# A change to a kernel

A Trainium2 kernel in Tile. Each change is traced through the code before it is run; then its result is given, and at the end why.

## The inputs

The reference program's inputs, by name, type and shape:

~~~text
x: float32 [32, 64, 256]
ctx_2048: float32 [32, 64, 256]
mask_1xSxS2_ff0: float32 [1, 64, 64]
L0_attn_Wq: float32 [256, 256]
L0_attn_Wk: float32 [256, 128]
L0_attn_Wv: float32 [256, 128]
L0_attn_Wo: float32 [256, 256]
L0_attn_lam_q1: float32 [8]
L0_attn_lam_k1: float32 [8]
L0_attn_lam_q2: float32 [8]
L0_attn_lam_k2: float32 [8]
L0_attn_g: float32 [16]
L0_xattn_W: float32 [64, 64]
L0_ffn_select_weight: float32 [8, 256, 8]
L0_ffn_select_mean_diff: float32 [8, 256]
L0_ffn_imp_center: float32 [8]
L0_ffn_imp_slope: float32 [8]
L0_ffn_lora_update: float32 [8, 256, 8]
L0_ffn_lora_degen: float32 [8, 256, 8]
L0_ffn_bias_w: float32 [8, 256]
L0_ffn_debias_w: float32 [8, 256]
L1_attn_A_log: float32 [32]
L1_attn_D: float32 [32]
L1_attn_B_w: float32 [64, 256]
L1_attn_B_b: float32 [64]
L1_attn_C_w: float32 [64, 256]
L1_attn_C_b: float32 [64]
L1_attn_dt_w: float32 [32, 256]
L1_attn_dt_b: float32 [32]
L1_attn_out_w: float32 [256, 256]
L1_attn_out_b: float32 [256]
L1_xattn_Wq: float32 [256, 2048]
L1_xattn_bq: float32 [2048]
L1_xattn_Wk: float32 [256, 512]
L1_xattn_bk: float32 [512]
L1_xattn_Wv: float32 [256, 512]
L1_xattn_bv: float32 [512]
L1_xattn_Wo: float32 [2048, 256]
L1_xattn_qn_w: float32 [128]
L1_xattn_kn_w: float32 [128]
L1_ffn_Wg: float32 [8, 256, 256]
L1_ffn_Wu: float32 [8, 256, 256]
L1_ffn_Wd: float32 [8, 256, 256]
L1_ffn_Ga: float32 [2, 256, 64]
L1_ffn_Gb: float32 [2, 64, 256]
L1_ffn_Ua: float32 [2, 256, 64]
L1_ffn_Ub: float32 [2, 64, 256]
L1_ffn_Da: float32 [2, 256, 64]
L1_ffn_Db: float32 [2, 64, 256]
L1_ffn_Wr: float32 [256, 8]
L1_ffn_temperature: float32 [1]
~~~

## The kernel

This version passes the check below. Parts that the changes do not touch are left out, as marked.

~~~python
import math
from contextlib import ExitStack
import numpy as np
import concourse.bass as bass
import concourse.tile as tile
from concourse import mybir
from concourse._compat import with_exitstack
F32 = mybir.dt.float32
F32R = mybir.dt.float32r
BF16 = mybir.dt.bfloat16
AF = mybir.ActivationFunctionType
ALU = mybir.AluOpType
AX = mybir.AxisListType
PSUM = bass.MemoryType.PSUM
P = 128
NT = 16
E = 256
FMAX = float(np.finfo(np.float32).max)
LN_EPS = 1e-5
RMS_EPS = 1e-6
LAMBDA_INIT = 0.8 - 0.6 * math.exp(-0.3 * 12)
SELU_L = 1.0507009873554804934193349852946
SELU_A = 1.6732632423543772848170429916717
ZC = 1.0 / math.e
ZL = 0.5 - math.log(4.0 / 3.0)
ZU = 0.5
def shape_constants():
# ... lines 28 to 37 left out
    for n, t in (("rotc", c8), ("rots", s8)):
        full = np.concatenate([np.tile(t * sc, (1, 32)), np.tile(t, (1, 16))], 1)
# ... lines 40 to 61 left out
    c["desc8"] = np.tile(np.arange(8, 0, -1, dtype=f), (P, 1))
    c["hsel"] = np.tile((np.arange(32)[None, :] == np.arange(4)[:, None]).astype(f).reshape(1, 128), (P, 1))
    return c
CONST_COLS = {k: v.shape[1] for k, v in shape_constants().items()}
CONST_OFF = {}
# ... lines 67 to 70 left out
CONST_N = _o
def const_array():
    return np.concatenate(list(shape_constants().values()), 1)
def f32(ap):
    return ap.bitcast(F32)
class Ctx:
    pass
class Banks:
    def __init__(self, k, st, name, **bufs):
        self.pool = st.enter_context(k.tc.tile_pool(name=name, bufs=1, space=PSUM, reuse_waits="tile"))
        self.bufs = bufs
    def tile(self, shape, dt, tag, name):
        return self.pool.tile(shape, dt, tag=tag, name=name, bufs=self.bufs[tag])
def bcast(ap, axis, n):
    a = ap.unsqueeze(axis)
    s = list(a.shape)
    s[axis] = n
    return a.broadcast_to(s)
def mm3(nc, ps, terms):
    ops = []
    for lh, ll, rh, rl in terms:
        ops += [(lh, rh), (lh, rl), (ll, rh)]
    n = len(ops)
    for i, (l, r) in enumerate(ops):
        nc.tensor.matmul(ps, lhsT=l, rhs=r, start=i == 0, stop=i == n - 1)
def mm1(nc, ps, terms):
    n = len(terms)
    for i, (l, r) in enumerate(terms):
        nc.tensor.matmul(ps, lhsT=l, rhs=r, start=i == 0, stop=i == n - 1)
def const_tile(k, pool, name, dtype=F32):
    nc = k.nc
    n = CONST_COLS[name]
    t = pool.tile([P, n], F32, name=f"c_{name}")
    nc.sync.dma_start(t, k.a["consts"][:, CONST_OFF[name] : CONST_OFF[name] + n])
    if dtype is F32:
        return t
    r = pool.tile([P, n], F32R, name=f"r_{name}")
    nc.vector.tensor_copy(r, t)
    return r
def split_weight(k, pool, src, name, eng=None):
    nc = k.nc
    hi = pool.tile(list(src.shape), F32R, name=f"{name}_hi")
    lo = pool.tile(list(src.shape), F32R, name=f"{name}_lo")
    nc.scalar.copy(hi, src)
    (eng or nc.gpsimd).tensor_tensor(lo, src, f32(hi), ALU.subtract)
    return hi, lo
def stage(k, shape, name):
    return k.stage.tile(shape, F32, tag="stage", name=name)
def bcast_row(k, pool, ap1d, n, name):
    t = pool.tile([P, n], F32, name=name)
    k.nc.sync.dma_start(t, ap1d.partition_broadcast(P))
    return t
def layernorm(k, pool, t, bufs=8, tag="xn"):
    nc = k.nc
    xt = k.x[:, t, :]
    st = pool.tile([P, 6], F32, tag="ln_st", name="ln_st", bufs=3)
    mv = pool.tile([P, 2], F32, tag="ln_mv", name="ln_mv", bufs=3)
    rs = pool.tile([P, 2], F32, tag="ln_rs", name="ln_rs", bufs=3)
    nc.vector.bn_stats(st, xt)
    nc.vector.bn_aggr(mv, st)
    nc.scalar.activation(rs[:, 0:1], mv[:, 1:2], AF.Ln, bias=k.ln_eps)
    nc.scalar.activation(rs[:, 1:2], rs[:, 0:1], AF.Exp, scale=-0.5)
    xn = pool.tile([P, E], F32, tag=tag, name=tag, bufs=bufs)
    nc.vector.tensor_scalar(xn, xt, mv[:, 0:1], rs[:, 1:2], ALU.subtract, ALU.mult)
    return xn
def transpose2(k, xn):
    nc = k.nc
    ps = k.ps.tile([P, 2, P], F32, tag="b1", name="xT_ps")
    for c in range(2):
        nc.tensor.transpose(ps[:, c, :], xn[:, c * P : (c + 1) * P], k.ident)
    return ps
def split_psum(k, pool, ps, shape, tag, bufs=3):
    nc = k.nc
    hi = pool.tile(shape, F32R, tag=f"{tag}h", name=f"{tag}h", bufs=bufs)
    lo = pool.tile(shape, F32R, tag=f"{tag}l", name=f"{tag}l", bufs=bufs)
    nc.scalar.copy(hi, ps)
    nc.vector.tensor_tensor(lo, ps, f32(hi), ALU.subtract)
    return hi, lo
def idle(n):
    for _ in range(n):
        yield
def drive(makers, every, ahead=None):
    todo, active, step = list(makers), [], 0
    while todo or active:
        if todo and step % every == 0:
            active.append(todo.pop(0)())
        step += 1
        for g in list(active):
            try:
                next(g)
            except StopIteration:
                active.remove(g)
        if ahead is not None:
            next(ahead, None)
    if ahead is not None:
        for _ in ahead:
            pass
def load_x(k, ts):
    xin = k.a["x"].rearrange("(t b) s e -> t (b s) e", b=2)
    for t in ts:
        k.nc.sync.dma_start(k.x[:, t, :], xin[t])
def l0_attn(k, ahead=None):
    nc, a = k.nc, k.a
    with ExitStack() as st:
        cp = st.enter_context(k.tc.tile_pool(name="a_c", bufs=1, reuse_waits="tile"))
        wp = st.enter_context(k.tc.tile_pool(name="a_w", bufs=3, reuse_waits="tile"))
        k.ps = Banks(k, st, "a_p", b1=2, s=2, p=2, av=1)
        wqkv = cp.tile([P, 2, 512], F32, name="wqkv")
# ... lines 179 to 185 left out
        cap = const_tile(k, cp, "cap")
        load_x(k, range(2, NT))
        wo = cp.tile([P, 2, E], F32, name="wo0")
        nc.sync.dma_start(wo, a["L0_attn_Wo"].rearrange("(c p) n -> p c n", p=P))
        gcol = cp.tile([P, 1], F32, name="gcol")
# ... lines 191 to 194 left out
        pr = cp.tile([P, 2, 8], F32, name="lam_pr")
        nc.vector.tensor_tensor(pr[:, 0, :], lq[0], lq[1], ALU.mult)
        nc.vector.tensor_tensor(pr[:, 1, :], lq[2], lq[3], ALU.mult)
        ls = cp.tile([P, 2], F32, name="lam_s")
        nc.vector.tensor_reduce(ls, pr, AX.X, ALU.add)
        nc.scalar.activation(ls, ls, AF.Exp)
        nlam = cp.tile([P, 1], F32, name="nlam")
# ... lines 202 to 204 left out
        for i in range(4):
            v = cp.tile([P, 2, 8, 34], F32, name=f"vbd{i}")
# ... lines 207 to 210 left out
        def tile_gen(t):
# ... lines 212 to 216 left out
            qkv = k.ps.tile([P, 512], F32, tag="b1", name="qkv")
# ... lines 218 to 225 left out
            t1 = wp.tile([P, 384], F32, tag="a_t1", name="a_t1")
            t2 = wp.tile([P, 384], F32, tag="a_t2", name="a_t2")
# ... lines 228 to 233 left out
            qk = wp.tile([P, 384], F32, tag="a_qk", name="a_qk")
# ... lines 235 to 242 left out
            tps = k.ps.tile([P, 3, P], F32, tag="b1", name="qkT_ps")
            for j in range(3):
                nc.tensor.transpose(tps[:, j, :], qk[:, j * P : j * P + P], k.ident)
            qT = wp.tile([P, 2, 2, 64], F32, tag="a_qT", name="a_qT")
            kT = wp.tile([P, P], F32, tag="a_kT", name="a_kT")
# ... lines 248 to 250 left out
            for b in range(2):
                kbd = wp.tile([P, 16, 64], F32, tag="a_kbd", name="a_kbd", bufs=3)
# ... lines 253 to 259 left out
            def scores(b):
                s1 = wp.tile([P, 16, 64], F32, tag="a_s1", name="a_s1", bufs=3)
                for n in range(2):
                    hs = slice(8 * n, 8 * n + 8)
                    sps = k.ps.tile([P, 8, 64], F32, tag="s", name="a_s")
                    nc.tensor.matmul(
                        sps, lhsT=qT[:, b].rearrange("p j s -> p (j s)"), rhs=kbds[b][:, hs, :], start=True, stop=True
                    )
                    nc.vector.scalar_tensor_tensor(s1[:, hs, :], sps, -FMAX, bcast(cap, 1, 8), ALU.max, ALU.min)
                mx = wp.tile([P, 16], F32, tag="a_mx", name="a_mx", bufs=3)
                nc.vector.tensor_reduce(mx, s1, AX.X, ALU.max)
                nc.gpsimd.tensor_tensor(s1, s1, bcast(mx, 2, 64), ALU.subtract)
                nc.scalar.activation(s1, s1, AF.Exp)
                s1s[b] = s1
            def values(b):
                s1 = s1s[b]
                pT = wp.tile([P, 8, P], F32, tag="a_pTs", name="a_pTs")
                for n in range(2):
                    pps = k.ps.tile([P, 4, P], F32, tag="p", name="a_pT")
                    for m in range(4):
                        i = 8 * n + 2 * m
                        nc.tensor.transpose(pps[:, m, :], s1[:, i : i + 2, :].rearrange("p i s -> p (i s)"), k.ident)
                    nc.scalar.copy(pT[:, 4 * n : 4 * n + 4, :], pps)
                for m in range(8):
                    for j in range(2):
                        nc.tensor.matmul(
                            av[64 * b : 64 * b + 64, j, 34 * m : 34 * m + 34],
                            lhsT=pT[:, m, 64 * j : 64 * j + 64],
                            rhs=vbd[:, b, m, :],
                            start=True,
                            stop=True,
                        )
# ... lines 292 to 294 left out
            av = k.ps.tile([P, 2, 512], F32, tag="av", name="a_av")
# ... lines 296 to 298 left out
            avv = av[:, :, 0:272].rearrange("p j (i d) -> p j i d", d=17)
            rc = wp.tile([P, 2, 16], F32, tag="a_rc", name="a_rc")
            nc.vector.reciprocal(rc, avv[:, :, :, 16])
            nc.vector.tensor_scalar(rc[:, 1, :], rc[:, 1, :], nlam, None, ALU.mult)
            o0 = wp.tile([P, 16, 16], F32, tag="a_o0", name="a_o0")
            o1 = wp.tile([P, 16, 16], F32, tag="a_o1", name="a_o1")
            nc.vector.tensor_tensor(o0, avv[:, 0, :, 0:16], bcast(rc[:, 0, :], 2, 16), ALU.mult)
            nc.vector.tensor_tensor(o1, avv[:, 1, :, 0:16], bcast(rc[:, 1, :], 2, 16), ALU.mult)
            nc.gpsimd.tensor_tensor(o0, o0, o1, ALU.add)
            nc.scalar.activation(o1, o0, AF.Square)
            ss = wp.tile([P, 16], F32, tag="a_ss", name="a_ss")
            nc.vector.tensor_reduce(ss, o1, AX.X, ALU.add)
            nc.scalar.activation(ss, ss, AF.Ln, bias=k.rms_eps, scale=1.0 / 16)
            nc.scalar.activation(ss, ss, AF.Exp, scale=-0.5)
            nc.gpsimd.tensor_tensor(o0, o0, bcast(ss, 2, 16), ALU.mult)
            yield
            ops = transpose2(k, o0.rearrange("p i d -> p (i d)"))
            oT = wp.tile([P, 2, P], F32, tag="a_oT", name="a_oT")
            nc.scalar.copy(oT, ops)
            yield
            yps = k.ps.tile([P, E], F32, tag="b1", name="a_y")
            mm1(nc, yps, [(oT[:, c, :], wo[:, c, :]) for c in range(2)])
            nc.vector.tensor_tensor(k.x[:, t, :], k.x[:, t, :], yps, ALU.add)
        drive([lambda t=t: tile_gen(t) for t in range(NT)], 1, ahead)
def xattn0_setup(k, cp):
    nc, a = k.nc, k.a
    c = k.xc = Ctx()
    c.kops, c.vops, c.zs = [], [], []
    yield from idle(4)
    for i in range(3):
        kop = cp.tile([P, 4, 4, E], F32R, name=f"kop{i}")
        for g in range(4):
            nc.gpsimd.memset(f32(kop[:, g]), 0.0)
            yield
        for h in range(4):
            nc.gpsimd.memset(f32(kop[32 * h : 32 * h + 32, :, h, :]), 1.0)
            yield
        c.kops.append(kop)
    for i in range(2):
        v = cp.tile([P, 2, 2, 4, 2, 32], F32, name=f"vop{i}")
        nc.gpsimd.memset(v, 0.0)
        for j in range(2):
            nc.gpsimd.memset(v[:, :, :, :, j, 16 + j : 17 + j], 1.0)
        c.vops.append(v)
        yield
        z = cp.tile([P, 2, 16, 32], BF16, name=f"zm{i}")
        nc.gpsimd.memset(z, 0.0)
        c.zs.append(z)
        yield
    c.selx = const_tile(k, cp, "selx", F32R)
    c.idb = cp.tile([P, P], BF16, name="x_idb")
    nc.vector.tensor_copy(c.idb, k.ident)
    c.bsel = const_tile(k, cp, "bsel")
    yield
    w64 = cp.tile([64, 64], F32, name="w64")
    nc.sync.dma_start(w64, a["L0_xattn_W"])
    wsp = cp.tile([64, 4, 32], F32, name="wsp")
    nc.gpsimd.memset(wsp, 0.0)
    nc.vector.tensor_copy(wsp[:, :, 0:16], w64.rearrange("o (g c) -> o g c", c=16))
    wps = k.ps.tile([P, 64], F32, tag="b1", name="x_wps")
    nc.tensor.transpose(wps, wsp.rearrange("o g c -> o (g c)"), k.ident[0:64, 0:64])
    c.wT = cp.tile([P, 64], F32, name="x_wT")
    nc.vector.tensor_copy(c.wT, wps)
def l0_xattn(k, ahead=None):
    nc, a = k.nc, k.a
    ctx = a["ctx_2048"]
    c_ = k.xc
    with ExitStack() as st:
        wp = st.enter_context(k.tc.tile_pool(name="x_w", bufs=2, reuse_waits="tile"))
        k.ps = Banks(k, st, "x_p", s=5, b1=2, y=1)
        dp = st.enter_context(k.tc.tile_pool(name="x_d", bufs=1, space=bass.MemoryType.DRAM))
        def tile_gen(t):
            craw = wp.tile([P, E], F32, tag="x_craw", name="x_craw", bufs=5)
            nc.sync.dma_start(craw, ctx[2 * t : 2 * t + 2].rearrange("b c n -> (b c) n"))
            xn = layernorm(k, wp, t)
            yield from idle(8)
            ch = wp.tile([P, E], F32R, tag="x_ch", name="x_ch")
            cl = wp.tile([P, E], F32R, tag="x_cl", name="x_cl")
            nc.scalar.copy(ch, craw)
            nc.gpsimd.tensor_tensor(cl, craw, f32(ch), ALU.subtract)
            scr = dp.tile([16, 3, 8, E], F32, tag="x_scr", name="x_scr", bufs=3)
            for r, src in enumerate((ch, cl, ch)):
                nc.sync.dma_start(scr[:, r], f32(src))
            xs = wp.tile([P, 2, E], F32R, tag="x_xs", name="x_xs", bufs=4)
# ... lines 383 to 393 left out
            qop = wp.tile([P, 4, E], F32R, tag="x_qop", name="x_qop", bufs=3)
            for gg in range(2):
                yield
                qp = k.ps.tile([P, 2, E], F32, tag="b1", name="x_q")
# ... lines 398 to 403 left out
            mneg = wp.tile([P, 2, 16], F32, tag="x_mneg", name="x_mneg")
            for g in range(4):
                for qc in range(2):
                    for n in range(2):
                        sps = k.ps.tile([P, 2, E], F32, tag="s", name="x_s")
# ... lines 409 to 419 left out
            mr = wp.tile([P, 2, 2, 16], F32, tag="x_mr", name="x_mr")
# ... lines 421 to 424 left out
            qom = wp.tile([P, 4, E], F32R, tag="x_qom", name="x_qom")
            yield from idle(2)
            cps = k.ps.tile([P, 2, P], F32, tag="b1", name="xT_ps")
# ... lines 428 to 436 left out
            for gg in range(2):
                zp = k.ps.tile([P, 2, E], F32, tag="b1", name="x_z")
# ... lines 439 to 451 left out
            for b in range(2):
                yps = k.ps.tile([P, E], F32, tag="y", name="x_y")
                for kc in range(2):
                    pT = wp.tile([P, 8, E], F32, tag="x_pT", name="x_pT", bufs=3)
                    for hg in range(2):
                        g = 2 * b + hg
                        for n in range(2):
                            sps = k.ps.tile([P, 2, E], F32, tag="s", name="x_st")
# ... lines 460 to 480 left out
                ys = wp.tile([P, E], F32, tag="x_ys", name="x_ys", bufs=4)
                nc.vector.tensor_copy(ys, yps)
                yss.append(ys)
            for b in range(2):
                yield
                ys = yss[b]
                rps = k.ps.tile([P, E], F32, tag="b1", name="x_r")
                nc.tensor.matmul(rps, lhsT=c_.bsel, rhs=ys, start=True, stop=True)
                rs = wp.tile([P, E], F32, tag="x_rs", name="x_rs")
# ... lines 490 to 493 left out
            ups = k.ps.tile([P, E], F32, tag="b1", name="x_u")
            for b in range(2):
                nc.tensor.matmul(ups[64 * b : 64 * b + 64, :], lhsT=c_.wT, rhs=yss[b], start=True, stop=True)
            mn = wp.tile([P, E], F32, tag="x_mn", name="x_mn")
            rl = wp.tile([P, E], F32, tag="x_rl", name="x_rl")
# ... lines 499 to 506 left out
        drive([lambda t=t: tile_gen(t) for t in range(NT)], 8, ahead)
def ffn0_setup(k, cp):
    nc, a = k.nc, k.a
    desc8 = const_tile(k, cp, "desc8")
    slope = bcast_row(k, cp, a["L0_ffn_imp_slope"], 8, "slope")
    center = bcast_row(k, cp, a["L0_ffn_imp_center"], 8, "center")
    w = cp.tile([P, 2, 136], F32, name="f_w0")
    prod = cp.tile([P, 2, 136], F32, name="f_prod")
    dg = cp.tile([P, 2, 64], F32, name="f_dg")
    yield
    for c in range(2):
        for dst, n in ((w[:, c, 0:64], "select_weight"), (w[:, c, 64:128], "lora_update"), (dg[:, c, :], "lora_degen")):
            nc.sync.dma_start(
                dst.rearrange("p (n s) -> p n s", s=8),
                a[f"L0_ffn_{n}"][:, c * P : c * P + P, :].rearrange("n p s -> p n s"),
            )
    md = stage(k, [8, 2, E], "f_md")
    nc.sync.dma_start(md[:, 0, :], a["L0_ffn_select_mean_diff"])
    nc.sync.dma_start(md[:, 1, :], a["L0_ffn_debias_w"])
    yield
    mps = k.ps.tile([P, 2, 2, 8], F32, tag="b1", name="f_mps")
    for i in range(2):
        for c in range(2):
            nc.tensor.transpose(mps[:, i, c, :], md[:, i, c * P : c * P + P], k.ident[0:8, 0:8])
    mT = cp.tile([P, 2, 2, 8], F32, name="f_mT")
    nc.vector.tensor_copy(mT, mps)
    nc.vector.tensor_copy(w[:, :, 128:136], mT[:, 0])
    yield
    for c in range(2):
        for i in range(2):
            nc.vector.tensor_tensor(
                prod[:, c, 64 * i : 64 * i + 64].rearrange("p (n s) -> p n s", s=8),
                w[:, c, 64 * i : 64 * i + 64].rearrange("p (n s) -> p n s", s=8),
                bcast(mT[:, i, c, :], 2, 8),
                ALU.mult,
            )
        nc.vector.tensor_tensor(prod[:, c, 128:136], mT[:, 0, c, :], mT[:, 0, c, :], ALU.mult)
    ones = cp.tile([P, P], F32, name="f_ones")
    nc.gpsimd.memset(ones, 1.0)
    yield
    ops = k.ps.tile([P, 136], F32, tag="b1", name="f_ops")
    mm1(nc, ops, [(ones, prod[:, c, :]) for c in range(2)])
    off = cp.tile([P, 136], F32, name="f_off")
    nc.vector.tensor_copy(off, ops)
    yield
    dps = k.ps.tile([64, 2, P], F32, tag="b1", name="f_dps")
    yield
    for c in range(2):
        nc.tensor.transpose(dps[:, c, :], dg[:, c, :], k.ident)
    dw = cp.tile([72, E], F32, name="f_dw")
    nc.vector.tensor_copy(dw[0:64, :], dps.rearrange("p c n -> p (c n)"))
    nc.sync.dma_start(dw[64:72, :], a["L0_ffn_bias_w"])
    k.fc = (w, off, center, slope, desc8, dw)
def ffn0(k, wp):
    nc = k.nc
    w, off, center, slope, desc8, dw = k.fc
    def tile_gen(t):
        xn = layernorm(k, wp, t, bufs=6, tag="f_xn")
        yield
        xps = transpose2(k, xn)
        xT = wp.tile([P, 2, P], F32, tag="f_xT", name="f_xT")
        nc.scalar.copy(xT, xps)
        yield
        pj = k.ps.tile([P, 136], F32, tag="b1", name="f_pj")
        mm1(nc, pj, [(xT[:, c, :], w[:, c, :]) for c in range(2)])
        junk = wp.tile([P, E], F32, tag="f_junk", name="f_junk")
        sm = wp.tile([P, 4], F32, tag="f_sm", name="f_sm")
        nc.scalar.activation(junk, xn, AF.Square, accum_out=sm[:, 0:1])
        tq = wp.tile([P, 8, 8], F32, tag="f_tq", name="f_tq")
        nc.vector.tensor_tensor(tq.rearrange("p n s -> p (n s)"), pj[:, 0:64], off[:, 0:64], ALU.subtract)
        nc.vector.tensor_tensor(tq, tq, tq, ALU.mult)
        s8 = wp.tile([P, 6, 8], F32, tag="f_s8", name="f_s8")
        nc.vector.tensor_reduce(s8[:, 0, :], tq, AX.X, ALU.add)
        nc.vector.scalar_tensor_tensor(s8[:, 1, :], pj[:, 128:136], -2.0, off[:, 128:136], ALU.mult, ALU.add)
        nc.vector.tensor_scalar(s8[:, 1, :], s8[:, 1, :], sm[:, 0:1], None, ALU.add)
        nc.vector.reciprocal(s8[:, 2, :], s8[:, 1, :])
        nc.vector.tensor_tensor(s8[:, 0, :], s8[:, 0, :], s8[:, 2, :], ALU.mult)
        nc.vector.tensor_tensor(s8[:, 0, :], s8[:, 0, :], center, ALU.subtract)
        nc.vector.tensor_tensor(s8[:, 0, :], s8[:, 0, :], slope, ALU.mult)
        nc.vector.tensor_scalar(s8[:, 0, :], s8[:, 0, :], -1.0, 87.0, ALU.mult, ALU.min)
        nc.scalar.activation(s8[:, 0, :], s8[:, 0, :], AF.Exp)
        nc.vector.tensor_scalar(s8[:, 0, :], s8[:, 0, :], 1.0, None, ALU.add)
        nc.vector.tensor_reduce(sm[:, 1:2], s8[:, 0, :], AX.X, ALU.min)
        nc.vector.reciprocal(sm[:, 2:3], sm[:, 1:2])
        nc.vector.scalar_tensor_tensor(s8[:, 3, :], s8[:, 0, :], sm[:, 1:2], desc8, ALU.is_equal, ALU.mult)
        nc.vector.tensor_reduce(sm[:, 1:2], s8[:, 3, :], AX.X, ALU.max)
        qt = wp.tile([P, 72], F32, tag="f_qt", name="f_qt")
        nc.vector.tensor_scalar(qt[:, 64:72], s8[:, 3, :], sm[:, 1:2], sm[:, 2:3], ALU.is_equal, ALU.mult)
        nc.vector.tensor_tensor(qt[:, 0:64], pj[:, 64:128], off[:, 64:128], ALU.subtract)
        q3 = qt[:, 0:64].rearrange("p (n h) -> p n h", h=8)
        nc.vector.tensor_tensor(q3, q3, bcast(qt[:, 64:72], 2, 8), ALU.mult)
        yield
        qps = k.ps.tile([72, P], F32, tag="b1", name="f_qps")
        nc.tensor.transpose(qps, qt, k.ident)
        qT = wp.tile([72, P], F32, tag="f_qT", name="f_qT")
        nc.scalar.copy(qT, qps)
        yield
        yps = k.ps.tile([P, E], F32, tag="b1", name="f_y")
        nc.tensor.matmul(yps, lhsT=qT, rhs=dw, start=True, stop=True)
        nc.vector.tensor_scalar(sm[:, 3:4], sm[:, 2:3], -1.0, 1.0, ALU.mult, ALU.add)
        nc.vector.scalar_tensor_tensor(junk, xn, sm[:, 3:4], k.x[:, t, :], ALU.mult, ALU.add)
        nc.vector.tensor_tensor(k.x[:, t, :], junk, yps, ALU.add)
    return tile_gen
def ssd_setup(k, cp):
    nc, a = k.nc, k.a
    U = const_tile(k, cp, "U")
    T = const_tile(k, cp, "T", F32R)
    wbc = cp.tile([P, 2, 160], F32, name="s_wbc")
    wout = cp.tile([P, 2, E], F32, name="s_wout")
# ... lines 616 to 623 left out
    for c in range(2):
        p1 = k.ps.tile([P, 160], F32, tag="b1", name="s_p1")
# ... lines 626 to 628 left out
        p2 = k.ps.tile([P, E], F32, tag="b1", name="s_p2")
# ... lines 630 to 633 left out
    bcb = cp.tile([64, 2], F32, name="s_bcb")
# ... lines 635 to 644 left out
    for i in range(3):
        xb = cp.tile([P, 32, 32], F32, name=f"xbd{i}")
# ... lines 647 to 649 left out
def ssd(k, wp):
    nc = k.nc
    wbc, wout, bcb, U, T, dtb, outb, an, dr, xbds = k.sc
    def tile_gen(t):
# ... lines 654 to 656 left out
        xT = wp.tile([P, 2, P], F32, tag="s_xT", name="s_xT", bufs=3)
        nc.scalar.copy(xT, xps)
        yield
        bc = k.ps.tile([64, 2, P], F32, tag="b1", name="s_bc")
        for i in range(2):
            mm1(nc, bc[:, i, :], [(wbc[:, c, 64 * i : 64 * i + 64], xT[:, c, :]) for c in range(2)])
        bct = wp.tile([64, 2, P], F32, tag="s_bct", name="s_bct", bufs=2)
# ... lines 664 to 666 left out
        dps = k.ps.tile([P, 96], F32, tag="b1", name="s_dps")
# ... lines 668 to 671 left out
        cbm = wp.tile([P, 64], F32, tag="s_cbm", name="s_cbm", bufs=6)
        nc.vector.tensor_tensor(cbm, dps[:, 32:96], U, ALU.mult)
        dt = wp.tile([P, 4, 32], F32, tag="s_dt", name="s_dt", bufs=6)
# ... lines 675 to 681 left out
        dAr = wp.tile([P, 2, 32], F32R, tag="s_dAr", name="s_dAr", bufs=6)
# ... lines 683 to 691 left out
        for hh in range(2):
            dl = [
                wp.tile([P, 16, 64], F32R, tag=f"s_dl{i}", name=f"s_dl{i}", bufs=3) for i in range(2)
# ... lines 695 to 702 left out
        for hh in range(2):
            dl = dls[hh]
            em = wp.tile([P, 16, 64], F32, tag="s_em", name="s_em", bufs=3)
            for n in range(2):
                hs = slice(8 * n, 8 * n + 8)
                aps = k.ps.tile([P, 8, 64], F32, tag="arg", name="s_arg")
# ... lines 709 to 713 left out
        yr = k.ps.tile([P, 8, 64], F32, tag="yr", name="s_yr")
# ... lines 715 to 728 left out
        ys = wp.tile([P, 8, 64], F32, tag="s_ys", name="s_ys", bufs=2)
        nc.scalar.copy(ys, yr)
        yn = k.ps.tile([P, 8, 4, 8], F32, tag="yn", name="s_yn")
# ... lines 732 to 737 left out
        y1 = wp.tile([P, E], F32, tag="s_y1", name="s_y1")
# ... lines 739 to 744 left out
        oT = wp.tile([P, 2, P], F32, tag="s_oT", name="s_oT", bufs=2)
        nc.scalar.copy(oT, ops)
        yield
        ops2 = k.ps.tile([P, E], F32, tag="b1", name="s_o")
        mm1(nc, ops2, [(oT[:, c, :], wout[:, c, :]) for c in range(2)])
        nc.vector.tensor_tensor(k.x[:, t, :], k.x[:, t, :], ops2, ALU.add)
    return tile_gen
def ffn0_ssd_setup(k, cp):
    yield from ffn0_setup(k, cp)
    yield
    yield from ssd_setup(k, cp)
def ffn0_ssd(k, ahead=None):
    with ExitStack() as st:
        wf = st.enter_context(k.tc.tile_pool(name="f_w", bufs=2, reuse_waits="tile"))
        ws = st.enter_context(k.tc.tile_pool(name="s_w", bufs=3, reuse_waits="tile"))
        k.ps = Banks(k, st, "s_p", b1=4, arg=2, yr=1, yn=1)
        f, s = ffn0(k, wf), ssd(k, ws)
        def tile_gen(t):
            yield from f(t)
            yield
            yield from s(t)
        drive([lambda t=t: tile_gen(t) for t in range(NT)], 1, ahead)
def l1_xattn_setup(k, cp):
    nc, a = k.nc, k.a
    c = k.cc = Ctx()
    yield from idle(3)
    def load_split(name, ap, n_c, n, step):
        hi = cp.tile([P, n_c, n], F32R, name=f"{name}h")
        lo = cp.tile([P, n_c, n], F32R, name=f"{name}l")
        for i in range(0, n_c):
            for j in range(0, n, step):
                s = stage(k, [P, step], "c_stage")
                nc.sync.dma_start(s, ap[i * P : i * P + P, j : j + step])
                nc.scalar.copy(hi[:, i, j : j + step], s)
                nc.gpsimd.tensor_tensor(lo[:, i, j : j + step], s, f32(hi[:, i, j : j + step]), ALU.subtract)
                yield
        setattr(c, name, (hi, lo))
    yield from load_split("wk", a["L1_xattn_Wk"], 2, 512, 512)
    yield from load_split("wv", a["L1_xattn_Wv"], 2, 512, 512)
    yield from load_split("wq", a["L1_xattn_Wq"], 2, 2048, 512)
    c.hsel = const_tile(k, cp, "hsel").rearrange("p (g m) -> p g m", m=32)
    c.ones = cp.tile([P, P], F32, name="c_ones")
    nc.gpsimd.memset(c.ones, 1.0)
    c.bq = cp.tile([P, 16], F32, name="c_bq")
    nc.sync.dma_start(c.bq, a["L1_xattn_bq"].rearrange("(h p) -> p h", p=P))
    c.bk = cp.tile([P, 4], F32, name="c_bk")
    nc.sync.dma_start(c.bk, a["L1_xattn_bk"].rearrange("(h p) -> p h", p=P))
    c.bv = bcast_row(k, cp, a["L1_xattn_bv"], 512, "c_bv")
    wqk = c.wqk = cp.tile([P, 2], F32, name="c_wqk")
    nc.sync.dma_start(wqk[:, 0:1], a["L1_xattn_qn_w"].unsqueeze(1))
    nc.sync.dma_start(wqk[:, 1:2], a["L1_xattn_kn_w"].unsqueeze(1))
    nc.vector.tensor_scalar(wqk[:, 0:1], wqk[:, 0:1], wqk[:, 1:2], 1.0 / math.sqrt(128.0), ALU.mult, ALU.mult)
    c.mask = cp.tile([P, 64], F32, name="c_mask")
    for b in range(2):
        nc.sync.dma_start(c.mask[64 * b : 64 * b + 64, :], a["mask_1xSxS2_ff0"][0])
    yield
    yield from load_split("wo", a["L1_xattn_Wo"], 16, E, E)
def l1_xattn(k, ahead=None):
    nc, a = k.nc, k.a
    ctx = a["ctx_2048"]
    c = k.cc
    hsel, ones, bq, bk, bv, wqk, mask = c.hsel, c.ones, c.bq, c.bk, c.bv, c.wqk, c.mask
    (wkh, wkl), (wvh, wvl), (wqh, wql), (woh, wol) = c.wk, c.wv, c.wq, c.wo
    with ExitStack() as st:
        wp = st.enter_context(k.tc.tile_pool(name="c_w", bufs=2, reuse_waits="tile"))
        k.ps = Banks(k, st, "c_p", b1=2, s=2, o=2, y=1, q=1)
        def pair_gen(u):
            craws, xns = [], []
            for i in range(2):
                t = 2 * u + i
                craw = wp.tile([P, E], F32, tag="c_craw", name="c_craw", bufs=2)
                nc.sync.dma_start(craw, ctx[2 * t : 2 * t + 2].rearrange("b c n -> (b c) n"))
                craws.append(craw)
                xns.append(layernorm(k, wp, t, bufs=2))
                yield from idle(8)
            yield from idle(12)
            cps = k.ps.tile([P, 2, E], F32, tag="b1", name="c_cps")
# ... lines 822 to 826 left out
            xps = k.ps.tile([P, 2, E], F32, tag="b1", name="c_xps")
# ... lines 828 to 832 left out
            kT = wp.tile([P, 4, E], F32, tag="c_kT", name="c_kT", bufs=2)
            qT = wp.tile([P, 16, E], F32, tag="c_qT", name="c_qT", bufs=2)
            ssq = wp.tile([P, E], F32, tag="c_ssq", name="c_ssq", bufs=1)
            sps = k.ps.tile([P, E], F32, tag="q", name="c_ssq")
            vs = []
            def key(h):
                kps = k.ps.tile([P, E], F32, tag="b1", name="c_kps")
                w = slice(h * P, h * P + P)
                mm3(nc, kps, [(wkh[:, c, w], wkl[:, c, w], ch[:, c, :], cl[:, c, :]) for c in range(2)])
                sq = wp.tile([P, E], F32, tag="c_ksq", name="c_ksq", bufs=2)
                nc.scalar.activation(kT[:, h, :], kps, AF.Identity, bias=bk[:, h : h + 1])
                nc.scalar.activation(sq, kT[:, h, :], AF.Square)
                return sq
            def key_norm(h, sq):
                rps = k.ps.tile([P, E], F32, tag="b1", name="c_krs")
                nc.tensor.matmul(rps, lhsT=ones, rhs=sq, start=True, stop=True)
                nc.scalar.activation(sq, rps, AF.Ln, bias=k.rms_eps, scale=1.0 / 128)
                nc.scalar.activation(sq, sq, AF.Exp, scale=-0.5)
                nc.vector.scalar_tensor_tensor(kT[:, h, :], kT[:, h, :], wqk[:, 0:1], sq, ALU.mult, ALU.mult)
            def value(i):
                vps = k.ps.tile([P, 512], F32, tag="b1", name="c_vps")
                w = slice(i * P, i * P + P)
                mm3(nc, vps, [(ch[:, c, w], cl[:, c, w], wvh[:, c, :], wvl[:, c, :]) for c in range(2)])
                v = wp.tile([P, 2, 512], F32, tag="c_v", name="c_v", bufs=4)
                nc.vector.tensor_tensor(v[:, 0, :], vps, bv, ALU.add)
                for b in range(2):
                    nc.sync.dma_start(v[64 - 64 * b : 128 - 64 * b, 1, :], v[64 * b : 64 * b + 64, 0, :])
                vs.append(v)
            def square_sum(sqs, hb):
                for g in range(4):
                    nc.tensor.matmul(
                        sps[32 * g : 32 * g + 32, :], lhsT=hsel[:, 2 * (hb % 2) + hb // 2, :], rhs=sqs[g], start=hb == 0, stop=hb == 3,
                        tile_position=(0, 32 * g),
                    )
            sqs = []
            for hb in range(4):
# ... lines 869 to 871 left out
                for g in range(4):
                    h = 4 * g + hb
                    qps = k.ps.tile([P, E], F32, tag="b1", name="c_qps")
# ... lines 875 to 877 left out
                    sq = wp.tile([P, E], F32, tag="c_qsq", name="c_qsq", bufs=5)
# ... lines 879 to 892 left out
            rT = k.ps.tile([P, 2, P], F32, tag="b1", name="c_rT")
            for i in range(2):
                nc.tensor.transpose(rT[:, i, :], ssq[:, i * P : i * P + P], k.ident)
            rs = wp.tile([P, 2, 4, 4], F32, tag="c_rs", name="c_rs", bufs=3)
# ... lines 897 to 902 left out
            for i in range(2):
                s1 = wp.tile([P, 16, 64], F32, tag="c_s1", name="c_s1", bufs=3)
                mx = wp.tile([P, 2, 16], F32, tag="c_mx", name="c_mx", bufs=3)
                s1s.append(s1)
                rsi = rs[:, i].rearrange("p g m -> p (g m)")
                for n in range(2):
                    hs = slice(8 * n, 8 * n + 8)
                    s_ps = k.ps.tile([P, 8, 64], F32, tag="s", name="c_s")
# ... lines 911 to 929 left out
            for i in range(2):
                t = 2 * u + i
                s5 = s1s[i].rearrange("p (m r) s -> p m (r s)", r=2)
                y_ps = k.ps.tile([P, E], F32, tag="y", name="c_y")
                def out_proj(v, oh, ol):
                    n = 0
                    for m in range(4):
                        h = 4 * v + m
                        for l, w in ((oh, woh), (oh, wol), (ol, woh)):
                            nc.tensor.matmul(
                                y_ps, lhsT=l[:, m, :], rhs=w[:, h, :], start=v == 0 and n == 0, stop=v == 3 and n == 11
                            )
                            n += 1
                late = None
                pT = None
                for v in range(4):
                    if v % 2 == 0:
                        p_ps = k.ps.tile([P, 4, P], F32, tag="s", name="c_pT")
                        for m in range(4):
                            nc.tensor.transpose(p_ps[:, m, :], s5[:, 2 * v + m, :], k.ident)
                        pT = wp.tile([P, 4, P], F32, tag="c_pTs", name="c_pTs", bufs=3)
                        nc.scalar.copy(pT, p_ps)
                        yield
                    oh = wp.tile([P, 4, P], F32R, tag="c_oh", name="c_oh", bufs=3)
                    ol = wp.tile([P, 4, P], F32R, tag="c_ol", name="c_ol", bufs=3)
                    o_ps = [k.ps.tile([P, 2, P], F32, tag="o", name="c_o") for r in range(2)]
# ... lines 956 to 979 left out
        drive([lambda u=u: pair_gen(u) for u in range(NT // 2)], 32, ahead)
def l1_ffn(k):
    nc, a = k.nc, k.a
    with ExitStack() as st:
        cp = st.enter_context(k.tc.tile_pool(name="m_c", bufs=1, reuse_waits="tile"))
        wp = st.enter_context(k.tc.tile_pool(name="m_w", bufs=2, reuse_waits="tile"))
        k.ps = Banks(k, st, "m_p", b1=2, gu=4, o=2)
        desc8 = const_tile(k, cp, "desc8")
        wr = cp.tile([P, 2, 8], F32, name="m_wr")
# ... lines 989 to 991 left out
        rt = cp.tile([P, 1], F32, name="m_rt")
        nc.vector.reciprocal(rt, tmp)
        zc = cp.tile([P, 1], F32, name="m_zc")
        nc.gpsimd.memset(zc, -ZC)
        xTh = cp.tile([P, 2, NT * P], F32R, name="m_xTh")
        xTl = cp.tile([P, 2, NT * P], F32R, name="m_xTl")
        lg = k.ps.tile([P, NT, 8], F32, tag="b1", name="m_lg")
        for t in range(NT):
            xn = layernorm(k, wp, t)
            xps = transpose2(k, xn)
            ts_ = slice(t * P, t * P + P)
            nc.scalar.copy(xTh[:, :, ts_], xps)
            nc.vector.tensor_tensor(xTl[:, :, ts_], xps, f32(xTh[:, :, ts_]), ALU.subtract)
            mm3(nc, lg[:, t, :], [(xTh[:, c, ts_], xTl[:, c, ts_], wrh[:, c, :], wrl[:, c, :]) for c in range(2)])
        sh = [P, NT, 8]
        inh = cp.tile(sh, F32, name="m_inh")
        zn = cp.tile(sh, F32, name="m_zn")
        w = cp.tile(sh, F32, name="m_wt")
        fb = cp.tile(sh, F32, name="m_fb")
        ex = cp.tile(sh, F32, name="m_ex")
        fw = cp.tile(sh, F32, name="m_fw")
        s1 = cp.tile([P, NT], F32, name="m_s1")
        s2 = cp.tile([P, NT], F32, name="m_s2")
        V = nc.vector
# ... lines 1016 to 1054 left out
        def load(e):
            parts = {}
            for n in ("Wg", "Wu", "Wd"):
                s = wp.tile([P, 2, E], F32, tag="m_ws", name=f"m_{n}", bufs=3)
                nc.sync.dma_start(s, a[f"L1_ffn_{n}"][e].rearrange("(c p) n -> p c n", p=P))
                if e < 2:
                    an, bn = {"Wg": ("Ga", "Gb"), "Wu": ("Ua", "Ub"), "Wd": ("Da", "Db")}[n]
                    la = wp.tile([P, 2, 64], F32, tag="m_la", name="m_la")
                    lb = wp.tile([64, E], F32, tag="m_lb", name="m_lb")
                    nc.sync.dma_start(la, a[f"L1_ffn_{an}"][e].rearrange("(c p) n -> p c n", p=P))
                    nc.sync.dma_start(lb, a[f"L1_ffn_{bn}"][e])
                    tp = k.ps.tile([64, 2, P], F32, tag="b1", name="m_tp")
                    for c in range(2):
                        nc.tensor.transpose(tp[:, c, :], la[:, c, :], k.ident)
                    laT = wp.tile([64, 2, P], F32, tag="m_laT", name="m_laT")
                    nc.vector.tensor_copy(laT, tp)
                    for c in range(2):
                        lp = k.ps.tile([P, E], F32, tag="b1", name="m_lp")
                        nc.tensor.matmul(lp, lhsT=laT[:, c, :], rhs=lb, start=True, stop=True)
                        nc.vector.tensor_tensor(s[:, c, :], s[:, c, :], lp, ALU.add)
                hi = wp.tile([P, 2, E], F32R, tag=f"m_{n}h", name=f"m_{n}h")
                lo = wp.tile([P, 2, E], F32R, tag=f"m_{n}l", name=f"m_{n}l")
# ... lines 1077 to 1081 left out
        def chunk_gen(e, q):
            if q == 2 and e < 7:
                weights[e + 1] = load(e + 1)
            parts = weights[e]
            qs = slice(q * 512, q * 512 + 512)
            mh, ml = [], []
            for f in range(2):
                fs = slice(f * P, f * P + P)
                gps = k.ps.tile([P, 512], F32, tag="gu", name="m_g")
                ups = k.ps.tile([P, 512], F32, tag="gu", name="m_u")
                for ps, n in ((gps, "Wg"), (ups, "Wu")):
                    h_, l_ = parts[n]
                    mm3(nc, ps, [(h_[:, c, fs], l_[:, c, fs], xTh[:, c, qs], xTl[:, c, qs]) for c in range(2)])
                sg = wp.tile([P, 512], F32, tag="m_sg", name="m_sg", bufs=3)
                nc.scalar.activation(sg, gps, AF.Silu)
                nc.vector.tensor_tensor(sg, sg, ups, ALU.mult)
                h_ = wp.tile([P, 512], F32R, tag=f"m_mh{f}", name=f"m_mh{f}", bufs=3)
                l_ = wp.tile([P, 512], F32R, tag=f"m_ml{f}", name=f"m_ml{f}", bufs=3)
                nc.scalar.copy(h_, sg)
                nc.gpsimd.tensor_tensor(l_, sg, f32(h_), ALU.subtract)
                mh.append(h_)
                ml.append(l_)
                yield
            yield
            for tt in range(4):
                t = 4 * q + tt
                ts_ = slice(tt * P, tt * P + P)
                ops = k.ps.tile([P, E], F32, tag="o", name="m_o")
                dh, dl = parts["Wd"]
                mm3(nc, ops, [(mh[f][:, ts_], ml[f][:, ts_], dh[:, f, :], dl[:, f, :]) for f in range(2)])
                nc.vector.scalar_tensor_tensor(
                    k.x[:, t, :], ops, w[:, t, e : e + 1], k.x[:, t, :], ALU.mult, ALU.add
                )
                if tt == 1:
                    yield
        drive([lambda e=e, q=q: chunk_gen(e, q) for e in range(8) for q in range(4)], 2)
LAYERS = (l0_attn, l0_xattn, ffn0_ssd, l1_xattn, l1_ffn)
def run_layers(k, layers):
    def setup(st, fn, layer, name, side):
        if layer not in layers:
            return None
        pool = st.enter_context(k.tc.tile_pool(name=name, bufs=1, side=side, reuse_waits="tile"))
        return fn(k, pool)
    def run(layer, ahead):
        ready, own[0] = own[0], ahead
        if layer not in layers:
            return
        if ready is not None:
            with ExitStack() as st:
                k.ps = Banks(k, st, layer.__name__ + "_p", b1=2)
                for _ in ready:
                    pass
        layer(k, ahead)
    own = [None]
    with ExitStack() as left:
        with ExitStack() as right:
            ahead = setup(right, xattn0_setup, l0_xattn, "x_c", "right")
            run(l0_attn, ahead)
            k.stage = left.enter_context(k.tc.tile_pool(name="stage", bufs=3, reuse_waits="tile"))
            ahead = setup(left, ffn0_ssd_setup, ffn0_ssd, "s_c", "left")
            run(l0_xattn, ahead)
        right = ExitStack()
        ahead = setup(right, l1_xattn_setup, l1_xattn, "c_c", "right")
        run(ffn0_ssd, ahead)
        run(l1_xattn, None) if ffn0_ssd not in layers else None
    run(l1_xattn, None) if ffn0_ssd in layers else None
    right.close()
    if l1_ffn in layers:
        l1_ffn(k)
@with_exitstack
def tile_decoder(ctx: ExitStack, tc: tile.TileContext, a: dict, out: bass.AP, layers=LAYERS):
# ... lines 1153 to 1155 left out
    gp = ctx.enter_context(tc.tile_pool(name="g", bufs=1))
    k.ident = const_tile(k, gp, "ident")
    k.ln_eps = gp.tile([P, 1], F32, name="ln_eps")
    nc.gpsimd.memset(k.ln_eps, LN_EPS)
    k.rms_eps = gp.tile([P, 1], F32, name="rms_eps")
    nc.gpsimd.memset(k.rms_eps, RMS_EPS)
    nc.scalar.preload_act_table_set("natural_log_exp_and_others")
    k.x = gp.tile([P, NT, E], F32, name="x")
    load_x(k, range(2) if l0_attn in layers else range(NT))
    run_layers(k, layers)
    xout = out.rearrange("(t b) s e -> t (b s) e", b=2)
    for t in range(NT):
        nc.sync.dma_start(xout[t], k.x[:, t, :])
_INS = [
# ... lines 1170 to 1182 left out
def kernel(**inputs):
# ... lines 1184 to 1189 left out
    for n, v in given.items():
        arrays[f"in_{n}_dram"] = v
        a[n] = nc.dram_tensor(f"in_{n}_dram", v.shape, mybir.dt.from_np(v.dtype), kind="ExternalInput").ap()
    out = nc.dram_tensor("out_0_dram", (32, 64, 256), F32, kind="ExternalOutput").ap()
# ... lines 1194 to 1198 left out
~~~

## The check

Each version is built for the chip and then run in the instruction-level simulator with its race detector on. The run must end, and the outputs must be finite and agree with the reference within bounds. A version can fail by a data race, a semaphore race, a deadlock, NaN or inf, wrong values, a read of memory that it has not written, or a refusal by the build. The simulator fills memory that was never written with NaN and refuses most reads of bytes that still belong to an earlier tile. Tile gives a tile its slot at its first write; tiles of one tag take their slots in the order in which the code first writes them, while other ready work may be reordered; a deadlock over slots is found when the kernel is built.

## Change 1, to the kernel above

~~~diff
--- before.py
+++ after.py
@@ -76,11 +76,16 @@
 class Ctx:
     pass
 class Banks:
-    def __init__(self, k, st, name, **bufs):
-        self.pool = st.enter_context(k.tc.tile_pool(name=name, bufs=1, space=PSUM, reuse_waits="tile"))
-        self.bufs = bufs
+    def __init__(self, pool):
+        self.pool = pool
+    def use(self, **banks):
+        self.banks = banks
+        self.turn = dict.fromkeys(banks, 0)
     def tile(self, shape, dt, tag, name):
-        return self.pool.tile(shape, dt, tag=tag, name=name, bufs=self.bufs[tag])
+        b = self.banks[tag]
+        i = b[self.turn[tag] % len(b)]
+        self.turn[tag] += 1
+        return self.pool.tile(shape, dt, tag=f"bank{i}", name=name)
 def bcast(ap, axis, n):
     a = ap.unsqueeze(axis)
     s = list(a.shape)
@@ -149,11 +154,13 @@
 def idle(n):
     for _ in range(n):
         yield
-def drive(makers, every, ahead=None):
-    todo, active, step = list(makers), [], 0
+def every(n, makers, start=0):
+    return [(start + n * i, m) for i, m in enumerate(makers)]
+def drive(todo, ahead=None):
+    todo, active, step = sorted(todo, key=lambda x: x[0]), [], 0
     while todo or active:
-        if todo and step % every == 0:
-            active.append(todo.pop(0)())
+        while todo and todo[0][0] <= step:
+            active.append(todo.pop(0)[1]())
         step += 1
         for g in list(active):
             try:
@@ -174,7 +181,7 @@
     with ExitStack() as st:
         cp = st.enter_context(k.tc.tile_pool(name="a_c", bufs=1, reuse_waits="tile"))
         wp = st.enter_context(k.tc.tile_pool(name="a_w", bufs=3, reuse_waits="tile"))
-        k.ps = Banks(k, st, "a_p", b1=2, s=2, p=2, av=1)
+        k.ps.use(b1=(0, 1), s=(2, 3), p=(4, 5), av0=(6,), av1=(7,))
         wqkv = cp.tile([P, 2, 512], F32, name="wqkv")
         nc.scalar.dma_start(wqkv[:, :, 0:256], a["L0_attn_Wq"].rearrange("(c p) n -> p c n", p=P))
         nc.scalar.dma_start(wqkv[:, :, 256:384], a["L0_attn_Wk"].rearrange("(c p) n -> p c n", p=P))
@@ -283,7 +290,7 @@
                 for m in range(8):
                     for j in range(2):
                         nc.tensor.matmul(
-                            av[64 * b : 64 * b + 64, j, 34 * m : 34 * m + 34],
+                            av[j][64 * b : 64 * b + 64, 34 * m : 34 * m + 34],
                             lhsT=pT[:, m, 64 * j : 64 * j + 64],
                             rhs=vbd[:, b, m, :],
                             start=True,
@@ -292,18 +299,19 @@
             scores(0)
             scores(1)
             yield
-            av = k.ps.tile([P, 2, 512], F32, tag="av", name="a_av")
+            av = [k.ps.tile([P, 272], F32, tag=f"av{j}", name="a_av") for j in range(2)]
             values(0)
             values(1)
             yield
-            avv = av[:, :, 0:272].rearrange("p j (i d) -> p j i d", d=17)
+            avv = [v.rearrange("p (i d) -> p i d", d=17) for v in av]
             rc = wp.tile([P, 2, 16], F32, tag="a_rc", name="a_rc")
-            nc.vector.reciprocal(rc, avv[:, :, :, 16])
+            for j in range(2):
+                nc.vector.reciprocal(rc[:, j, :], avv[j][:, :, 16])
             nc.vector.tensor_scalar(rc[:, 1, :], rc[:, 1, :], nlam, None, ALU.mult)
             o0 = wp.tile([P, 16, 16], F32, tag="a_o0", name="a_o0")
             o1 = wp.tile([P, 16, 16], F32, tag="a_o1", name="a_o1")
-            nc.vector.tensor_tensor(o0, avv[:, 0, :, 0:16], bcast(rc[:, 0, :], 2, 16), ALU.mult)
-            nc.vector.tensor_tensor(o1, avv[:, 1, :, 0:16], bcast(rc[:, 1, :], 2, 16), ALU.mult)
+            nc.vector.tensor_tensor(o0, avv[0][:, :, 0:16], bcast(rc[:, 0, :], 2, 16), ALU.mult)
+            nc.vector.tensor_tensor(o1, avv[1][:, :, 0:16], bcast(rc[:, 1, :], 2, 16), ALU.mult)
             nc.gpsimd.tensor_tensor(o0, o0, o1, ALU.add)
             nc.scalar.activation(o1, o0, AF.Square)
             ss = wp.tile([P, 16], F32, tag="a_ss", name="a_ss")
@@ -319,7 +327,7 @@
             yps = k.ps.tile([P, E], F32, tag="b1", name="a_y")
             mm1(nc, yps, [(oT[:, c, :], wo[:, c, :]) for c in range(2)])
             nc.vector.tensor_tensor(k.x[:, t, :], k.x[:, t, :], yps, ALU.add)
-        drive([lambda t=t: tile_gen(t) for t in range(NT)], 1, ahead)
+        drive(every(1, [lambda t=t: tile_gen(t) for t in range(NT)]), ahead)
 def xattn0_setup(k, cp):
     nc, a = k.nc, k.a
     c = k.xc = Ctx()
@@ -365,7 +373,7 @@
     c_ = k.xc
     with ExitStack() as st:
         wp = st.enter_context(k.tc.tile_pool(name="x_w", bufs=2, reuse_waits="tile"))
-        k.ps = Banks(k, st, "x_p", s=5, b1=2, y=1)
+        k.ps.use(b1=(0, 1), s=(2, 3, 4, 5, 6), y=(7,))
         dp = st.enter_context(k.tc.tile_pool(name="x_d", bufs=1, space=bass.MemoryType.DRAM))
         def tile_gen(t):
             craw = wp.tile([P, E], F32, tag="x_craw", name="x_craw", bufs=5)
@@ -504,7 +512,7 @@
             nc.vector.scalar_tensor_tensor(
                 k.x[:, t, :], mn, -SELU_L * SELU_A, k.x[:, t, :], ALU.add, ALU.add
             )
-        drive([lambda t=t: tile_gen(t) for t in range(NT)], 8, ahead)
+        drive(every(8, [lambda t=t: tile_gen(t) for t in range(NT)]), ahead)
 def ffn0_setup(k, cp):
     nc, a = k.nc, k.a
     desc8 = const_tile(k, cp, "desc8")
@@ -757,13 +765,13 @@
     with ExitStack() as st:
         wf = st.enter_context(k.tc.tile_pool(name="f_w", bufs=2, reuse_waits="tile"))
         ws = st.enter_context(k.tc.tile_pool(name="s_w", bufs=3, reuse_waits="tile"))
-        k.ps = Banks(k, st, "s_p", b1=4, arg=2, yr=1, yn=1)
+        k.ps.use(b1=(0, 1, 6, 7), arg=(2, 3), yr=(4,), yn=(5,))
         f, s = ffn0(k, wf), ssd(k, ws)
         def tile_gen(t):
             yield from f(t)
             yield
             yield from s(t)
-        drive([lambda t=t: tile_gen(t) for t in range(NT)], 1, ahead)
+        drive(every(1, [lambda t=t: tile_gen(t) for t in range(NT)]), ahead)
 def l1_xattn_setup(k, cp):
     nc, a = k.nc, k.a
     c = k.cc = Ctx()
@@ -807,7 +815,7 @@
     (wkh, wkl), (wvh, wvl), (wqh, wql), (woh, wol) = c.wk, c.wv, c.wq, c.wo
     with ExitStack() as st:
         wp = st.enter_context(k.tc.tile_pool(name="c_w", bufs=2, reuse_waits="tile"))
-        k.ps = Banks(k, st, "c_p", b1=2, s=2, o=2, y=1, q=1)
+        k.ps.use(b1=(0, 1), s=(2, 3), o=(4, 5), y=(6,), q=(7,))
         def pair_gen(u):
             craws, xns = [], []
             for i in range(2):
@@ -977,13 +985,13 @@
                 out_proj(*late)
                 yield
                 nc.vector.tensor_tensor(k.x[:, t, :], k.x[:, t, :], y_ps, ALU.add)
-        drive([lambda u=u: pair_gen(u) for u in range(NT // 2)], 32, ahead)
+        drive(every(32, [lambda u=u: pair_gen(u) for u in range(NT // 2)]), ahead)
 def l1_ffn(k):
     nc, a = k.nc, k.a
     with ExitStack() as st:
         cp = st.enter_context(k.tc.tile_pool(name="m_c", bufs=1, reuse_waits="tile"))
         wp = st.enter_context(k.tc.tile_pool(name="m_w", bufs=2, reuse_waits="tile"))
-        k.ps = Banks(k, st, "m_p", b1=2, gu=4, o=2)
+        k.ps.use(b1=(0, 1), gu=(2, 3, 4, 5), o=(6, 7))
         desc8 = const_tile(k, cp, "desc8")
         wr = cp.tile([P, 2, 8], F32, name="m_wr")
         nc.sync.dma_start(wr, a["L1_ffn_Wr"].rearrange("(c p) n -> p c n", p=P))
@@ -1114,7 +1122,7 @@
                 )
                 if tt == 1:
                     yield
-        drive([lambda e=e, q=q: chunk_gen(e, q) for e in range(8) for q in range(4)], 2)
+        drive(every(2, [lambda e=e, q=q: chunk_gen(e, q) for e in range(8) for q in range(4)]))
 LAYERS = (l0_attn, l0_xattn, ffn0_ssd, l1_xattn, l1_ffn)
 def run_layers(k, layers):
     def setup(st, fn, layer, name, side):
@@ -1127,10 +1135,9 @@
         if layer not in layers:
             return
         if ready is not None:
-            with ExitStack() as st:
-                k.ps = Banks(k, st, layer.__name__ + "_p", b1=2)
-                for _ in ready:
-                    pass
+            k.ps.use(b1=(0, 1))
+            for _ in ready:
+                pass
         layer(k, ahead)
     own = [None]
     with ExitStack() as left:
@@ -1154,6 +1161,7 @@
     k = Ctx()
     k.nc, k.tc, k.a = nc, tc, a
     gp = ctx.enter_context(tc.tile_pool(name="g", bufs=1))
+    k.ps = Banks(ctx.enter_context(tc.tile_pool(name="banks", bufs=1, space=PSUM)))
     k.ident = const_tile(k, gp, "ident")
     k.ln_eps = gp.tile([P, 1], F32, name="ln_eps")
     nc.gpsimd.memset(k.ln_eps, LN_EPS)
~~~

### Trace

1. The diff, in its order.
   - `Banks` becomes a wrapper over one pool. `use` maps each old tag to a tuple of bank numbers and zeroes `turn`; `tile` picks `b[turn % len(b)]`, and the pool tag becomes `bank{i}` with no `bufs` argument.
   - `every` and `drive`: the start schedule becomes explicit pairs.
   - `l0_attn`: b1 on 0,1; s on 2,3; p on 4,5; av0 on 6; av1 on 7. `av` becomes two `[P, 272]` tiles, and the reciprocal becomes two.
   - `l0_xattn`: b1 on 0,1; s on 2 to 6; y on 7.
   - `ffn0_ssd`: b1 on 0,1,6,7; arg on 2,3; yr on 4; yn on 5.
   - `l1_xattn`: b1 on 0,1; s on 2,3; o on 4,5; y on 6; q on 7.
   - `l1_ffn`: b1 on 0,1; gu on 2 to 5; o on 6,7.
   - `run_layers`: the drain of `ready` uses b1 on 0,1.
   - `tile_decoder`: creates pool `banks` with `bufs=1` in PSUM.

2. Does the space fit? The tags are bank0 to bank7, one buffer each. The largest printed tiles are `[P, 512]`, `[P, 2, E]`, `[P, 4, P]` and `[P, 8, 64]` in F32, 2048 bytes per partition, exactly one bank. The total is 8 × 2048 = 16384 bytes, and the Trainium skill's PSUM page gives 16 KiB per partition. The old two-bank `[P, 2, 512]` tile is gone. It fits.

3. Does `drive` start the same generators at the same steps? Old: one pop when `step % every == 0`. New: pairs (0,m0), (n,m1), and so on, popped while the start is at most `step`. With n = 8 the pops fall at steps 0, 8, ..., 120; with n = 1 at 0 to 15; with n = 2 and 32 makers at 0 to 62. `sorted` has a key, so it never compares the lambdas. If `active` empties early, the loop still counts `step` up while `todo` remains, as before. The schedules are equal.

4. Are the split `av` tiles legal and complete? Writes: `av[j][64 * b : 64 * b + 64, 34 * m : 34 * m + 34]`; m = 0 gives columns 0 to 33, m = 3 gives 102 to 135, m = 7 gives 238 to 271, inside 272. Both b halves are written. Reads: `avv[j]` is `[P, 16, 17]`; column 16 gives `[P, 16]`, matching `rc[:, j, :]`, and 0:16 gives `[P, 16, 16]`. Both `rc` rows are written before the multiply by `nlam`. VectorE may read PSUM, and each operation has one PSUM tensor input. Correct.

5. Can bank 6 or 7 block in `l0_attn`? Tile t writes av in one step and reads it in the next. `drive` walks `active` oldest first, so tile t's reads precede tile t+1's first write in code order. The order of release and reuse agrees, so no cycle arises here.

6. Does sharing a bank tag across phases lose a wait? The pool stays open, so a later phase's tile on `bank2` is simply the next tile of that tag, and Tile holds its first write until the earlier tile's accessors finish. There is no unordered reuse.

7. What does rotation change? Before, a tag with `bufs=2` gave a new tile any free slot. Now every second call of b1 is bound to the same bank, whether or not the other bank is free. A tile that outlives two later calls of its tag therefore becomes a question: is there any printed one?

8. Candidates outside `l1_ffn`. In `ffn0_setup`, `dps` is called, then a `yield`, then it is written; the slot comes at the first write, so other b1 tiles may pass before it without being held by it, and its transposes and copy come together. `pj` in `ffn0` is last read before the next yield, and four banks rotate there. In `l1_xattn` the long-lived `sps` has its own tag q, and `y_ps` its own y; two `o_ps` tiles per v take banks 4 and 5, one each. Lines in `l0_xattn`, `ssd` and `l1_xattn` are partly left out and are not judged.

9. `l1_ffn`. After `k.ps.use(b1=(0, 1), ...)` the line `lg = k.ps.tile([P, NT, 8], F32, tag="b1", name="m_lg")` takes a b1 turn. The left-out lines before it could only shift which bank that is; call it bank X, the other Y. The loop then runs `xps = transpose2(k, xn)`, which makes one b1 tile, and `mm3(nc, lg[:, t, :], ...)`, which writes `lg`.
   - t = 0: `xps` takes Y. Transposes write it, ScalarE and VectorE read it into `xTh` and `xTl`, and `mm3` first writes `lg[:, 0, :]`, so `lg` takes bank X.
   - t = 1: `xps` takes the next turn, bank X, held by `lg`.
   - Were it to go on, t = 7 would need X again, and t = 15 too.

10. Can `lg` be released before the t = 1 transpose? Its accessors include `mm3` into `lg[:, 1, :]` to `lg[:, 15, :]`, all in the printed loop. `mm3` at t = 1 reads `xTh[:, c, ts_]` and `xTl`, filled from the t = 1 `xps`. So `xps` waits for `lg`'s release, the release waits for the t = 1 `mm3`, and that waits for `xps`. Reordering cannot help: it is a data dependence, not a queue order.

11. Could the order of first writes break the ring, with the t = 1 `xps` written before `lg`? Tiles of one tag are first written in code order, and `lg`'s t = 0 write precedes the t = 1 transpose in code. If `xps` did go first, the t = 0 `mm3` would be out of order for tag X. The ring stays closed. The old version had no ring: with `bufs=2`, `lg` held one slot and every `xps` reused the other after its two readers.

12. Is `l1_ffn` always built? `LAYERS` contains it and `run_layers` calls `l1_ffn(k)`. Nothing between resets the turn inside the loop, and `layernorm` makes no PSUM tile.

13. Weighing. The split av, the capacity and the drive schedule close. The b1 rotation in `l1_ffn` makes a circular wait at t = 1 on every schedule, which should be found when the kernel is built. No race or wrong value can be met before that. The forecast is a deadlock over the slot of the bank that holds `lg`.

Verdict before the run: it deadlocks (chance of passing: 4 in 100).

### Result

The version deadlocked.

~~~text
DeadlockException: Deadlock detected!
Tile xT_ps_14721 (needed by I-14722, InstMatmult from kernel.py::145) is waiting for a slot of tag 'bank0' of pool 'banks' (bufs=1); all of that tag's slots are held by m_lg_14691.
Tile m_lb_15107 (needed by I-15109, InstDMACopy from kernel.py::1073) is waiting for a slot of tag 'm_lb' (without tag= or offset=, a tile's tag is its name) of pool 'm_w' (bufs=2); all of that tag's slots are held by m_lb_15065, m_lb_15086.
Tile m_Wg_15241 (needed by I-15242, InstDMACopy from kernel.py::1067) is waiting for a slot of tag 'm_ws' of pool 'm_w' (bufs=3); all of that tag's slots are held by m_Wd_15104, m_Wg_15062, m_Wu_15083.
Tile m_la_15243 (needed by I-15245, InstDMACopy from kernel.py::1072) is waiting for a slot of tag 'm_la' (without tag= or offset=, a tile's tag is its name) of pool 'm_w' (bufs=2); all of that tag's slots are held by m_la_15085, m_la_15106.
If the tiles on a line above must be live at the same time, raise bufs= for their tag or give some of them another tag.
  line 1202, in kernel: with tile.TileContext(nc) as tc:
~~~

## Trying a fix

Steps 9 and 10 found this fault: `xT_ps_14721` waits for 'bank0', the pool's one buffer there, held by `m_lg_14691`. The `m_lb`, `m_Wg` and `m_la` lines likely follow from it. `lg` needs a bank outside the b1 rotation; bank 7 suits, as `o` starts later.

~~~diff
--- before.py
+++ after.py
@@ -992,5 +992,5 @@
         cp = st.enter_context(k.tc.tile_pool(name="m_c", bufs=1, reuse_waits="tile"))
         wp = st.enter_context(k.tc.tile_pool(name="m_w", bufs=2, reuse_waits="tile"))
-        k.ps.use(b1=(0, 1), gu=(2, 3, 4, 5), o=(6, 7))
+        k.ps.use(b1=(0, 1), gu=(2, 3, 4, 5), o=(6, 7), lg=(7,))
         desc8 = const_tile(k, cp, "desc8")
         wr = cp.tile([P, 2, 8], F32, name="m_wr")
@@ -1004,5 +1004,5 @@
         xTh = cp.tile([P, 2, NT * P], F32R, name="m_xTh")
         xTl = cp.tile([P, 2, NT * P], F32R, name="m_xTl")
-        lg = k.ps.tile([P, NT, 8], F32, tag="b1", name="m_lg")
+        lg = k.ps.tile([P, NT, 8], F32, tag="lg", name="m_lg")
         for t in range(NT):
             xn = layernorm(k, wp, t)
~~~

With `lg` on bank 7, banks 0 and 1 alternate between `xps` tiles whose two readers need no later tile, so the ring opens. The first `m_o` on bank 7 waits for the last reader of `lg`, likely in the left-out routing lines, and that reader needs no `m_o`. No PSUM is added. What remains is a race or wrong value that the failed build hid; no earlier layer's tile is in the message. Chance of passing: 88 in 100.

The patched version passed the check.

The run confirms that moving `lg` off the b1 turn removes the deadlock, and that the build, race detector and outputs hold; the patched version was not run on a chip. The patch cures the fault and keeps the change. It adds one tie: the first `m_o` tile on bank 7 must wait until `lg` is released, where an `o` bank had no such tie. No other printed place shows the slip.

## Why change 1 failed

The rule that decides the case is that a tile waits for a free buffer of its own tag, whatever other tags have free. It comes from the code, where `bank{i}` carries no `bufs` argument in a pool with `bufs=1`, and from the message. Before the change `b1=2` put both buffers under one tag, so each `xps` could take whichever one `lg` did not hold.

On a chip. The build stops while the instructions are being ordered, so no program exists and nothing reaches a chip.

The trace in hindsight. The forecast before the run was right, and steps 9 and 10 decided it.

Step 8 left `l0_xattn`, `ssd` and `l1_xattn` open because lines are left out. The patched version changes only the bank of `lg` and passes, which settles those rotations for the build and the simulator. Step 6 is likewise borne out there.

To carry over. When a pool tag with several buffers becomes a fixed rotation over single-buffer tags, look for each tile that outlives as many later calls of its tag as the rotation has banks, and check whether any of its accessors depends, directly or through other tiles, on a later tile that the rotation puts on the same bank.
